# A change to a kernel

A Trainium2 kernel in Tile. Each change is traced through the code before it is run; then its result is given, and at the end why.

## The inputs

From the reference program:

~~~python
kernel_name = 'mk_conv_preact_d2_conv_nchw32_4fd965'
def setup_inputs(seed: int = 0):
    np.random.seed(seed)
    _w = jnp.asarray
    def _rec_inputs():
        import jax
        import jax.numpy as jnp
        _gk = jax.random.key(seed)
        x = -0.00033 + 1 * jax.random.normal(jax.random.fold_in(_gk, 1), (8, 32, 252, 252), jnp.float32)
        return x
    x = _rec_inputs()
    def _L0_conv_setup():
        import jax, jax.numpy as jnp
        import numpy as np
        key = jax.random.key(seed)
        k1, k2 = jax.random.split(key)
        x = jax.random.normal(k1, (8, 32, 252, 252), dtype=jnp.float32)
        weight = jax.random.normal(k2, (32, 32, 5, 5), dtype=jnp.float32)
        return {'x': x, 'weight': weight}
    _L0_conv_all = _L0_conv_setup()
    _L0_conv_in = {k: v for k, v in _L0_conv_all.items() if k in ('weight', )}
    del _L0_conv_all
    def _L1_conv_setup():
        import jax, jax.numpy as jnp
        import numpy as np
        key = jax.random.key(seed)
        k1, k2 = jax.random.split(key)
        x = jax.random.normal(k1, (8, 32, 252, 252), dtype=jnp.float32)
        weight = jax.random.normal(k2, (32, 32, 5, 5), dtype=jnp.float32)
        return {'x': x, 'weight': weight}
    _L1_conv_all = _L1_conv_setup()
    _L1_conv_in = {k: v for k, v in _L1_conv_all.items() if k in ('weight', )}
    del _L1_conv_all
    return {
        "x": x,
        "L0_conv_weight": _L0_conv_in["weight"],
        "L1_conv_weight": _L1_conv_in["weight"],
    }
~~~

## The kernel

This version passes the check below.

~~~python
from contextlib import ExitStack
import concourse.bass as bass
import concourse.tile as tile
from concourse import mybir
from concourse.masks import make_identity
from concourse._compat import with_exitstack
F32 = mybir.dt.float32
BF16 = mybir.dt.bfloat16
AF = mybir.ActivationFunctionType
ALU = mybir.AluOpType
AX = mybir.AxisListType
E = mybir.EngineType
P = 128
Q = 32
EPS = 1e-5
SLOT = 15.3
@with_exitstack
def tile_conv_preact_x2(ctx: ExitStack, tc: tile.TileContext, x: bass.AP, w0: bass.AP, w1: bass.AP, out: bass.AP):
    nc = tc.nc
    B, C, H, W = x.shape
    K = w0.shape[1]
    assert (C, K, H, W) == (32, 5, 252, 252)
    NB = H // 2
    NT = 4
    ROWS = 4 * NT
    NCH = 8
    WIN = (NB + 2, NB + 3)
    WOUT = (NB, NB + 1)
    WMAX = WIN[1]
    NPIX = NB * NB
    PIECE = 1134
    NPIECE = NPIX // PIECE
    NU = 6 * 3 * P
    const = ctx.enter_context(tc.tile_pool(name="const", bufs=1))
    xpool = ctx.enter_context(tc.tile_pool(name="xpool", bufs=2))
    spool = ctx.enter_context(tc.tile_pool(name="spool", bufs=2))
    ypool = ctx.enter_context(tc.tile_pool(name="ypool", bufs=9))
    tpool = ctx.enter_context(tc.tile_pool(name="tpool", bufs=6))
    vpool = ctx.enter_context(tc.tile_pool(name="vpool", bufs=1))
    cpool = ctx.enter_context(tc.tile_pool(name="cpool", bufs=1))
    wpool = ctx.enter_context(tc.tile_pool(name="wpool", bufs=3))
    opool = ctx.enter_context(tc.tile_pool(name="opool", bufs=2))
    small = ctx.enter_context(tc.tile_pool(name="small", bufs=2))
    dram = ctx.enter_context(tc.tile_pool(name="dram", bufs=1, space=bass.MemoryType.DRAM))
    psum = ctx.enter_context(tc.tile_pool(name="psum", bufs=2, space=bass.MemoryType.PSUM))
    psum_sums = ctx.enter_context(tc.tile_pool(name="psum_sums", bufs=1, space=bass.MemoryType.PSUM))
    V, A, G, T, S = nc.vector, nc.scalar, nc.gpsimd, nc.tensor, nc.sync
    stt = V.scalar_tensor_tensor
    table = []
    def at(t: float, fn, *args, **kw):
        table.append((t, len(table), fn, args, kw))
    sums13 = psum_sums.tile([P, 2, 512], F32, tag="sums13", name="sums13")
    sums05 = psum_sums.tile([P, 2, 512], F32, tag="sums05", name="sums05")
    def quad(cp: int, rp: int) -> slice:
        q = 2 * cp + rp
        return slice(q * Q, (q + 1) * Q)
    quads = [(cp, rp) for cp in range(2) for rp in range(2)]
    halves = [slice(0, 64), slice(64, 128)]
    def runs(rows):
        got = []
        for i, r in enumerate(rows):
            if got and r == got[-1][1] + 2 * got[-1][2]:
                got[-1][2] += 1
            else:
                got.append([i, r, 1])
        return got
    def image_row(r: int) -> int:
        if r < 0:
            return -r if r == -1 else 0
        return {252: 250, 253: 249, 254: 2, 255: 3, 256: 3}.get(r, r)
    xs, xtail = {}, {}
    def load(b: int, c: int, lo: int, n: int):
        if lo == ROWS:
            xtail[b] = small.tile([P, 2, 256], F32, tag="xtail", name=f"xtail_{b}")
        elif lo == 0:
            xs[b, c] = xpool.tile([P, ROWS, 256], F32, tag="xs", name=f"xs_{b}_{c}")
        t = xtail[b] if lo == ROWS else xs[b, c][:, lo : lo + n]
        q0 = c * ROWS + lo
        for cp, rp in quads:
            rows = [image_row(2 * (q0 + i) - 3 + rp) for i in range(n)]
            for i, r, m in runs(rows):
                S.dma_start(t[quad(cp, rp), i : i + m, 1 - cp : 1 - cp + W], x[b, :, r : r + 2 * m - 1 : 2, :])
    def borders(b: int, c: int, lo: int, n: int):
        t = xtail[b] if lo == ROWS else xs[b, c][:, lo : lo + n]
        G.tensor_copy(t[0:64, :, 0:255:254], t[0:64, :, 2:251:248])
        G.tensor_copy(t[64:128, :, 252:253], t[64:128, :, 250:251])
        G.tensor_copy(t[64:128, :, 254:255], t[64:128, :, 2:3])
    def parts(b: int, c: int):
        if b == 0 and c < 2:
            return (((0, 10), (10, 6)), ((0, 2), (2, 6), (8, 8)))[c]
        return ((0, 8), (8, 8)) + (((ROWS, 2),) if c == NCH - 1 else ())
    ident = const.tile([P, P], F32, tag="ident", name="ident")
    member = const.tile([P, C // 2], F32, tag="member", name="member")
    member2 = const.tile([P, C // 2], F32, tag="member2", name="member2")
    avg = {}
    coef = const.tile([P, 2], F32, tag="coef", name="coef")
    eye = const.tile([P, Q], F32, tag="eye", name="eye")
    resid = const.tile([P, 6, Q], F32, tag="resid", name="resid")
    def matrices():
        avg_yy = const.tile([P, 4, C // 2, 2], F32, tag="avg_yy", name="avg_yy")
        avg_sy = const.tile([P, 4, C // 2, 2], F32, tag="avg_sy", name="avg_sy")
        avg_ss = const.tile([P, C // 2, 8], F32, tag="avg_ss", name="avg_ss")
        V.tensor_reduce(member, ident.rearrange("p (g j) -> p g j", j=8), axis=AX.X, op=ALU.add)
        for q in range(4):
            for e in range(2):
                G.tensor_scalar(avg_sy[:, q, :, e], member, 1.0 / 8, None, ALU.mult)
        for j in range(8):
            G.tensor_scalar(avg_ss[:, :, j], member, 1.0 / 8, None, ALU.mult)
        V.tensor_reduce(member2, ident.rearrange("p (q g e) -> p g q e", q=4, e=2), axis=AX.XY, op=ALU.add)
        for q in range(4):
            for e in range(2):
                G.tensor_scalar(avg_yy[:, q, :, e], member2, 1.0 / 8, None, ALU.mult)
        avg["yy"] = avg_yy.rearrange("p q g e -> p (q g e)")
        avg["sy"] = avg_sy.rearrange("p q g e -> p (q g e)")
        avg["ss"] = avg_ss.rearrange("p g j -> p (g j)")
        for i, v in enumerate((1.0, 6.0)):
            V.memset(coef[:, i : i + 1], v)
    def open_sums():
        for bank in (sums13, sums05):
            for e in range(2):
                for q in range(4):
                    T.matmul(bank[:, e, q * P : (q + 1) * P], ident, ident, start=(q == 0), stop=True, skip_group_check=True)
    GR = ((0.25, -1 / 6, -1 / 6, 1 / 24, 1 / 24, 0.0), (0.0, -1 / 6, 1 / 6, 1 / 12, -1 / 12, 0.0))
    def residual():
        V.tensor_reduce(eye, ident.rearrange("p (q o) -> p o q", o=Q), axis=AX.X, op=ALU.add)
        for cp, rp in quads:
            for k in range(6):
                G.tensor_scalar(resid[quad(cp, rp), k, :], eye[quad(cp, rp), :], GR[1 - rp][k], None, ALU.mult)
    stats, norm = {}, {}
    def begin_sums(b: int, l: int):
        n = (NPIECE, NCH)[l]
        stats[b, l] = (
            small.tile([P, 2, n], F32, tag=f"acc{l}", name=f"acc_{b}_{l}"),
            small.tile([P, 1], F32, tag=f"negk{l}", name=f"negk_{b}_{l}"),
        )
    def first_sum(b: int, l: int, i: int, n: int, src, junk, reduce: bool = False):
        if i == 0:
            begin_sums(b, l)
        acc, negk = stats[b, l]
        if reduce:
            V.tensor_reduce(acc[:, 0, i : i + 1], src, axis=AX.X, op=ALU.add)
        else:
            A.activation(junk, src, AF.Identity, accum_out=acc[:, 0, i : i + 1])
        if i == 0:
            A.activation(negk, acc[:, 0, 0:1], AF.Copy, scale=-1.0 / n)
    def second_sum(b: int, l: int, i: int, src, junk):
        acc, negk = stats[b, l]
        A.activation(junk, src, AF.Square, bias=negk, accum_out=acc[:, 1, i : i + 1])
    def root_table():
        t = small.tile([P, 1], F32, tag="std", name="std_first")
        A.activation(t, coef[:, 0:1], AF.Sqrt)
    pieces = {}
    def load_piece(b: int, i: int):
        src = x[b].rearrange("ch h w -> (ch h w)").rearrange("(p n) -> p n", p=P)
        if b == 0:
            t = ypool.tile([P, PIECE], F32, tag="y", name=f"st_{b}_{i}")
        else:
            t = spool.tile([P, PIECE], F32, tag="st", name=f"st_{b}_{i}")
        S.dma_start(t, src[:, i * PIECE : (i + 1) * PIECE])
        pieces[b, i] = t
    def piece_sum(b: int, i: int, reduce: bool = False):
        first_sum(b, 0, i, PIECE, pieces[b, i], pieces[b, i], reduce)
    def piece_squares(b: int, i: int, reduce: bool = False):
        t = pieces[b, i]
        junk = vpool.tile([P, PIECE], BF16, tag="junk", name=f"junk_{b}_{i}") if reduce else t
        second_sum(b, 0, i, t, junk)
    def piece_sums(t: float, b: int, i: int, reduce: bool = False, late: float = 0):
        at(t + late, piece_sum, b, i, reduce)
        at(t, piece_squares, b, i, reduce)
    def tiny(name: str, b: int, l: int, n: int = 1):
        return small.tile([P, n], F32, tag=name, name=f"{name}_{b}_{l}")
    chain = {}
    def moments(b: int, l: int):
        acc, negk = stats.pop((b, l))
        tot = tiny("tot", b, l, 2)
        V.tensor_reduce(tot, acc, axis=AX.X, op=ALU.add)
        mv = tiny("mv", b, l, 2)
        V.tensor_scalar(mv, tot, 1.0 / NPIX, None, ALU.mult)
        dk = tiny("dk", b, l)
        V.tensor_add(dk, mv[:, 0:1], negk)
        nvar = tiny("nvar", b, l)
        stt(nvar, dk, dk, mv[:, 1:2], ALU.mult, ALU.subtract)
        chain[b, l] = [mv, nvar]
    spare = []
    def group_mean(b: int, l: int):
        mv = chain[b, l][0]
        pm = spare[-1][:, 1, 509:511]
        T.matmul(pm[:, 0:1], avg[("ss", "yy")[l]], mv[:, 0:1], start=True, stop=True)
        if l == 0:
            T.matmul(pm[:, 1:2], avg["sy"], mv[:, 0:1], start=True, stop=True)
        chain[b, l].append(pm)
    def deviations(b: int, l: int):
        mv, nvar, pm = chain[b, l]
        n = 2 - l
        mean = tiny("mean", b, l, 2)
        V.tensor_copy(mean[:, 0:n], pm[:, 0:n])
        m = tiny(f"means{l}", b, l, 2)
        V.tensor_scalar(m, coef, mean[:, n - 1 : n], None, ALU.mult)
        dev = tiny("dev", b, l)
        V.tensor_sub(dev, mv[:, 0:1], mean[:, 0:1])
        sq = tiny("sq", b, l)
        stt(sq, dev, dev, nvar, ALU.mult, ALU.subtract)
        norm[b, l] = [None, m]
        chain[b, l] = [sq]
    def group_var(b: int, l: int):
        pv = spare[-1][:, 1, 511:512]
        T.matmul(pv, avg[("sy", "yy")[l]], chain[b, l][0], start=True, stop=True)
        chain[b, l] = [pv]
    def variance(b: int, l: int):
        var = tiny("var", b, l)
        V.tensor_scalar(var, chain[b, l][0], EPS, None, ALU.add)
        std = tiny("std", b, l)
        A.activation(std, var, AF.Sqrt)
        chain[b, l] = [var, std]
    def inverse(b: int, l: int):
        var, std = chain.pop((b, l))
        inv = tiny("inv", b, l)
        V.reciprocal(inv, std)
        fix = tiny("fix", b, l)
        V.tensor_mul(fix, inv, inv)
        V.tensor_mul(fix, fix, var)
        V.tensor_scalar(fix, fix, -0.5, 1.5, ALU.mult, ALU.add)
        rstd = tiny(f"rstd{l}", b, l)
        V.tensor_mul(rstd, inv, fix)
        norm[b, l][0] = rstd
    def finish_stats(t: float, b: int, l: int):
        for dt, fn in (
            (0, moments), (0.9, group_mean), (2.7, deviations), (6.05, group_var), (6.8, variance), (7.8, inverse)
        ):
            at(t + dt, fn, b, l)
    udram, uraw, wraw, scaled = {}, {}, {}, {}
    def load_weights(l: int, eng):
        t = ypool.tile([P, K, K, C], F32, tag="y", name=f"wraw{l}")
        for q in range(4):
            eng.dma_start(t[q * Q : (q + 1) * Q], (w0, w1)[l])
        wraw[l] = t
    def transform_weights(l: int, v):
        blocks = ypool.tile([P, 3, 3, P], F32, tag="y", name=f"blocks{l}")
        v.memset(blocks, 0.0)
        for cp, rp in quads:
            for cq, rq in quads:
                rr = [i for i in range(3) if 0 <= 2 * i - rp + rq < K]
                cc = [i for i in range(3) if 0 <= 2 * i - cp + cq < K]
                a, e = 2 * rr[0] - rp + rq, 2 * cc[0] - cp + cq
                n, m = len(rr), len(cc)
                to = (2 * cq + rq) * Q
                v.tensor_copy(
                    blocks[quad(cp, rp), rr[0] : rr[0] + n, cc[0] : cc[0] + m, to : to + Q],
                    wraw[l][quad(cp, rp), a : a + 2 * n - 1 : 2, e : e + 2 * m - 1 : 2, :],
                )
                yield
        u = wpool.tile([P, 6, 3, P], F32, tag="u", name=f"uraw{l}")
        g2, g1, g0 = (blocks[:, i] for i in range(3))
        for fn, *args in (
            (v.tensor_scalar, u[:, 0], g0, 0.25, None, ALU.mult),
            (v.tensor_copy, u[:, 5], g2),
            (v.tensor_add, u[:, 3], g0, g2),
            (v.tensor_add, u[:, 1], u[:, 3], g1),
            (v.tensor_scalar, u[:, 1], u[:, 1], -1 / 6, None, ALU.mult),
            (v.tensor_sub, u[:, 2], g1, u[:, 3]),
            (v.tensor_scalar, u[:, 2], u[:, 2], 1 / 6, None, ALU.mult),
            (v.tensor_scalar, g2, g2, 4.0, None, ALU.mult),
            (v.tensor_add, g0, g0, g2),
            (v.tensor_scalar, g1, g1, 2.0, None, ALU.mult),
            (v.tensor_add, u[:, 3], g0, g1),
            (v.tensor_scalar, u[:, 3], u[:, 3], 1 / 24, None, ALU.mult),
            (v.tensor_sub, u[:, 4], g0, g1),
            (v.tensor_scalar, u[:, 4], u[:, 4], 1 / 24, None, ALU.mult),
        ):
            fn(*args)
            yield
        uraw[l] = u
        while True:
            yield
    def keep_weights(l: int):
        d = dram.tile([P, NU], F32, tag=f"ud{l}", name=f"ud{l}")
        A.dma_start(d, uraw[l].rearrange("p k c q -> p (k c q)"))
        udram[l] = d
    def fetch_weights(b: int, l: int):
        u = wpool.tile([P, 6, 3, P], F32, tag="u", name=f"u_{b}_{l}")
        S.dma_start(u.rearrange("p k c q -> p (k c q)"), udram[l])
        scaled[b, l] = u
    pairs = (slice(2, 5, 2), slice(1, 4, 2), slice(0, 6, 5))
    def scale_weights(b: int, l: int, nth: int):
        ks = pairs[nth]
        if (b, l) == (0, 0) and nth == 0:
            scaled[b, l] = wpool.tile([P, 6, 3, P], F32, tag="u", name="u_0_0")
        u = scaled[b, l]
        src = uraw[0] if (b, l) == (0, 0) else u
        flat = "p k c q -> p k (c q)"
        A.activation(u[:, ks].rearrange(flat), src[:, ks].rearrange(flat), AF.Copy, scale=norm[b, l][0])
    def add_residual(b: int, l: int, nth: int):
        u, ks = scaled[b, l], pairs[nth]
        for cp, rp in quads:
            to = (2 * (1 - cp) + (1 - rp)) * Q
            dst = u[quad(cp, rp), ks, 1 + cp, to : to + Q]
            V.tensor_add(dst, dst, resid[quad(cp, rp), ks])
    ts = {}
    ytile, ytail = {}, {}
    def transform(t0: float, b: int, l: int, c: int):
        wi = WIN[l]
        got = {}
        def differences(j0: int, j1: int):
            if l == 0:
                t = xs[b, c][:, :, 0:256:2]
                nxt = xs[b, c + 1] if c + 1 < NCH else xtail[b]
                nxt = nxt[:, :, 0:256:2]
            else:
                t = ytile[b, c]
                nxt = ytile[b, c + 1] if c + 1 < NCH else ytail[b]
            if j0 == 0:
                got["v"] = vpool.tile([P, ROWS, wi], F32, tag="v", name=f"v_{b}_{l}_{c}")
                got["u"] = vpool.tile([P, 2, NT, wi], F32, tag="u12", name=f"u12_{b}_{l}_{c}")
            v, u1, u2 = got["v"], got["u"][:, 0], got["u"][:, 1]
            r0, r1 = 4 * j0, min(4 * j1, ROWS - 2)
            k1 = min(j1, NT - 1)
            V.tensor_sub(v[:, r0:r1], t[:, r0 + 2 : r1 + 2], t[:, r0:r1])
            stt(u1[:, j0:j1], t[:, r0 + 1 : 4 * j1 : 4], -4.0, t[:, r0 + 3 : 4 * j1 : 4], ALU.mult, ALU.add)
            stt(u2[:, j0:k1], t[:, r0 + 2 : 4 * k1 : 4], -4.0, t[:, r0 + 4 : 4 * k1 + 1 : 4], ALU.mult, ALU.add)
            if j1 == NT:
                V.tensor_sub(v[:, r1:ROWS], nxt[:, 0:2], t[:, r1:ROWS])
                stt(u2[:, k1], t[:, r1], -4.0, nxt[:, 0], ALU.mult, ALU.add)
        def points24(j0: int, j1: int):
            if j0 == 0:
                t = tpool.tile([P, 2, NT, wi], F32, tag="t", name=f"t24_{b}_{l}_{c}")
                ts[b, l, c] = {0: t}
            t = ts[b, l, c][0]
            got["vt"] = got["v"].rearrange("p (t i) w -> p t i w", i=4)
            vt, j = got["vt"], slice(j0, j1)
            V.tensor_sub(t[:, 0, j], got["u"][:, 1, j], got["u"][:, 0, j])
            stt(t[:, 1, j], vt[:, j, 1], -2.0, vt[:, j, 2], ALU.mult, ALU.add)
        def points13():
            t = tpool.tile([P, 2, NT, wi], F32, tag="t", name=f"t13_{b}_{l}_{c}")
            stt(t[:, 0], got["u"][:, 1], norm[b, l][1][:, 1:2], got["u"][:, 0], ALU.add, ALU.add)
            stt(t[:, 1], got["vt"][:, :, 1], 2.0, got["vt"][:, :, 2], ALU.mult, ALU.add)
            ts[b, l, c][1] = t
        def points05():
            t = tpool.tile([P, NT, 2, wi], F32, tag="t", name=f"t05_{b}_{l}_{c}")
            stt(t, got["vt"][:, :, 0:2], -4.0, got["vt"][:, :, 2:4], ALU.mult, ALU.add)
            ts[b, l, c][2] = t
        for j0, j1 in ((0, 2), (2, 4)) if (b, l, c) == order[0] else ((0, NT),):
            at(t0 + 0.1 * j0, differences, j0, j1)
            at(t0 + (3.6 if j1 - j0 == NT else 0.1 * j1), points24, j0, j1)
        at(t0 + 4.9, points13)
        at(t0 + 6.2, points05)
    def conv(t0: float, b: int, l: int, c: int):
        wo = WOUT[l]
        n = NT * wo
        got = {}
        def product(k: int, j0: int = 0, j1: int = NT):
            which, e = {2: (0, 0), 4: (0, 1), 1: (1, 0), 3: (1, 1), 0: (2, 0), 5: (2, 1)}[k]
            if k == 2 and j0 == 0:
                got["ps"] = psum.tile([P, 2, 512], F32, tag="ps", name=f"ps_{b}_{l}_{c}")
                spare[:] = [got["ps"]]
            ps, u, t = (got["ps"], sums13, sums05)[which], scaled[b, l], ts[b, l, c][which]
            rhs = t[:, :, e] if which == 2 else t[:, e]
            dst = ps[:, e, 0:n].rearrange("p (t w) -> p t w", t=NT)[:, j0:j1]
            for i in range(3):
                T.matmul(
                    dst,
                    u[:, k, 2 - i, :],
                    rhs[:, j0:j1, i : i + wo],
                    start=(which == 0 and i == 0),
                    stop=(i == 2),
                    skip_group_check=(which > 0),
                )
        def rows(a):
            return a.rearrange("p (t w) -> p t w", t=NT)
        def yrow(i: int):
            cols = slice(1, 1 + wo) if l == 0 else slice(0, wo)
            return got["y"][:, i:ROWS:4, cols]
        def seed():
            A.copy(sums13[:, :, 0:n], got["ps"][:, :, 0:n])
        def sums(e: int):
            if e == 0:
                got["s"] = cpool.tile([P, 2, n], F32, tag="s", name=f"s_{b}_{l}_{c}")
                A.activation(got["s"][:, 0], sums13[:, 0, 0:n], AF.Identity, bias=norm[b, l][1][:, 0:1])
            else:
                A.copy(got["s"][:, 1], sums13[:, 1, 0:n])
        def differences(e: int):
            if e == 0:
                got["d"] = cpool.tile([P, 2, n], F32, tag="d", name=f"d_{b}_{l}_{c}")
            stt(got["d"][:, e], got["ps"][:, e, 0:n], -2.0, got["s"][:, e], ALU.mult, ALU.add)
        def outer():
            s, d = got["s"], got["d"]
            V.tensor_add(sums05[:, 0, 0:n], s[:, 0], s[:, 1])
            stt(sums05[:, 1, 0:n], d[:, 1], 8.0, d[:, 0], ALU.mult, ALU.add)
        def inner():
            s, d = got["s"], got["d"]
            got["y"] = ypool.tile([P, ROWS, (WMAX, wo)[l]], F32, tag="y", name=f"y_{b}_{l}_{c}")
            if l == 0:
                ytile[b, c] = got["y"]
            stt(yrow(1), rows(d[:, 1]), 2.0, rows(d[:, 0]), ALU.mult, ALU.add)
            stt(yrow(2), rows(s[:, 1]), 4.0, rows(s[:, 0]), ALU.mult, ALU.add)
        def finish():
            for e, i in ((0, 0), (1, 3)):
                A.copy(yrow(i), rows(sums05[:, e, 0:n]))
        if (b, l, c) == order[0]:
            for j in (0, 2):
                at(t0, product, 2, j, j + 2)
                at(t0, product, 4, j, j + 2)
        else:
            at(t0, product, 2)
            at(t0 + 2.55, product, 4)
        at(t0 + 5.2, seed)
        at(t0 + 10.2, product, 1)
        at(t0 + 12.75, product, 3)
        at(t0 + 12.9, sums, 0)
        at(t0 + 13.7, differences, 0)
        t1 = t0 + SLOT
        at(t1 + 0.1, sums, 1)
        at(t1 + 0.8, differences, 1)
        at(t1 + 1.4, outer)
        at(t1 + 2.7, inner)
        at(t1 + 5.1, product, 0)
        at(t1 + 7.65, product, 5)
        at(t1 + 10.3, finish)
        (keep if l == 0 else store)(t1 + 11.5, b, c, got)
    def keep(t0: float, b: int, c: int, got):
        lo, hi = (1 if c == 0 else 0), (ROWS - 1 if c == NCH - 1 else ROWS)
        def stat(which: int):
            src = got["y"][:, lo:hi, 1 : 1 + NB]
            if which == 0:
                got["junk"] = vpool.tile([P, ROWS, NB], BF16, tag="junk", name=f"junk_{b}_{c}")
                first_sum(b, 1, c, (hi - lo) * NB, src, got["junk"][:, lo:hi])
            else:
                second_sum(b, 1, c, src, got["junk"][:, lo:hi])
        def reflect():
            y, copy = got["y"], A.copy
            copy(y[:, :, 0:1], y[:, :, 1:2])
            copy(y[0:64, :, NB + 1 : NB + 2], y[0:64, :, NB : NB + 1])
            copy(y[64:128, :, NB + 1 : NB + 2], y[64:128, :, NB - 1 : NB])
            copy(y[:, :, NB + 2 : NB + 3], y[:, :, 2:3])
            if c == 0:
                copy(y[:, 0, :], y[:, 1, :])
                t = ytail[b] = small.tile([P, 2, WMAX], F32, tag="ytail", name=f"ytail_{b}")
                copy(t, y[:, 2:4, :])
            if c == NCH - 1:
                for cp in range(2):
                    copy(y[quad(cp, 0), ROWS - 1, :], y[quad(cp, 0), ROWS - 2, :])
                    copy(y[quad(cp, 1), ROWS - 1, :], y[quad(cp, 1), ROWS - 3, :])
        last = c == NCH - 1
        at(t0 + (4.7 if last else 0), reflect)
        at(t0 + (0 if last else 4.6), stat, 0)
        at(t0 + (1.45 if last else 6.6), stat, 1)
    def store(t0: float, b: int, c: int, got):
        def interleave(h: int, s: int):
            if s == 0:
                got["o", h] = opool.tile([P, 4, 2 * WOUT[1]], F32, tag="o", name=f"o_{b}_{c}_{h}")
            for cp in range(2):
                A.copy(got["o", h][halves[s], :, cp::2], got["y"][halves[cp], 8 * h + 4 * s : 8 * h + 4 * s + 4, :])
        def send(h: int):
            o = got.pop(("o", h))
            for s in range(2):
                for rp in range(2):
                    r = 2 * (c * ROWS + 8 * h + 4 * s) - 1 + rp
                    use = [i for i in range(4) if 0 <= r + 2 * i < H]
                    if not use:
                        continue
                    i, m = use[0], len(use)
                    q = 2 * s + rp
                    S.dma_start(
                        out[b, :, r + 2 * i : r + 2 * i + 2 * m - 1 : 2, :], o[q * Q : (q + 1) * Q, i : i + m, 1 : 1 + W]
                    )
        at(t0, interleave, 0, 0)
        at(t0 + 2.2, interleave, 0, 1)
        at(t0 + 3.7, send, 0)
        at(t0 + 4.6, interleave, 1, 0)
        at(t0 + 5.9, interleave, 1, 1)
        at(t0 + 7.4, send, 1)
    order = [(0, 0, c) for c in range(NCH)]
    for k in range((B - 1) * NCH):
        order += [(1 + k // NCH, 0, k % NCH), (k // NCH, 1, k % NCH)]
    order += [(B - 1, 1, c) for c in range(NCH)]
    for n in ((0, 1, 0), (B - 2, 1, NCH - 2)):
        i = order.index(n)
        order[i : i + 2] = order[i + 1], n
    slot = {n: i for i, n in enumerate(order)}
    inputs = [(b, c) for b in range(B) for c in range(NCH)]
    t0 = -100.0
    at(t0, load_weights, 0, A)
    for i in range(5):
        at(t0, load_piece, 0, i)
    at(t0, make_identity, nc, ident)
    at(t0 + 0.55, root_table)
    at(t0 + 0.2, open_sums)
    at(t0 + 0.5, matrices)
    at(t0 + 0.7, residual)
    steps = transform_weights(0, V)
    for i in range(32):
        at(t0 + 2, next, steps)
    for i in range(NPIECE):
        piece_sums(t0 + 2 * i + 5, 0, i, i % 2 == 1)
        if i + 4 < NPIECE and i:
            at(t0 + 2 * i + 5.5, load_piece, 0, i + 4)
    t0 = -60.0
    for i in range(2):
        for part in parts(*inputs[i]):
            at(t0 + i, load, *inputs[i], *part)
            at(t0 + i + 0.5, borders, *inputs[i], *part)
    at(t0 + 2, load_weights, 1, S)
    t0 = -20.0
    at(t0, lambda: spare.append(psum.tile([P, 2, 512], F32, tag="ps", name="ps_first")))
    finish_stats(t0, 0, 0)
    transform(t0 + 8.6, *order[0])
    for j in range(3):
        at(t0 + 8.5 + j / 10, scale_weights, 0, 0, j)
        at(t0 + (9.3, 12, 14)[j], add_residual, 0, 0, j)
    for part in parts(*inputs[2]):
        at(t0 + 16, load, *inputs[2], *part)
        at(t0 + 23, borders, *inputs[2], *part)
    at(t0 + 16, keep_weights, 0)
    steps = transform_weights(1, G)
    for i in range(32):
        at(8.0 + i // 5 * SLOT, next, steps)
    at(8 * SLOT, keep_weights, 1)
    for i, (b, l, c) in enumerate(order):
        t0 = i * SLOT
        conv(t0, b, l, c)
        if i + 1 < len(order):
            transform(t0 + 4.2, *order[i + 1])
            nb, nl, ncx = order[i + 1]
            k = inputs.index((nb, ncx)) + 2
            if nl == 0 and k < len(inputs):
                for part in parts(*inputs[k]):
                    at(t0 + 6.8, load, *inputs[k], *part)
                    at(t0 + 17.0, borders, *inputs[k], *part)
        if l == 0 and b + 1 < B:
            if c == 0:
                at(t0 + 1.0, load_piece, b + 1, 0)
                at(t0 + 1.0, load_piece, b + 1, 1)
            if c < NPIECE // 2:
                for j in range(2):
                    p = 2 * c + j
                    t = t0 + (1.5 * j if b == 0 else j * SLOT) + (13.7 if b + c == 0 else 6.5)
                    if b == 0 and p:
                        piece_sums(t, b + 1, p, True, 5.2 if c else 0)
                    else:
                        piece_sums(t, b + 1, p)
                    if p + 2 < NPIECE:
                        at(t + (7.8 if b == 0 else 2.8), load_piece, b + 1, p + 2)
            if c == 2:
                at(t0 + 14, fetch_weights, b + 1, 0)
            if c == NCH - 1:
                finish_stats(t0 + 4.1, b + 1, 0)
                for j in range(3):
                    at(t0 + (13.0, SLOT + 0.9, SLOT + 2)[j], scale_weights, b + 1, 0, j)
                    at(t0 + (14.6, SLOT + 4, SLOT + 4)[j], add_residual, b + 1, 0, j)
        if l == 0 and c == NCH - 1:
            t0 += SLOT
            at(t0 + 10.5, fetch_weights, b, 1)
            finish_stats(t0 + SLOT + 4.1, b, 1)
            for j in range(3):
                at(t0 + SLOT + (13.0, SLOT + 0.9, SLOT + 2)[j], scale_weights, b, 1, j)
                at(t0 + SLOT + (14.6, SLOT + 4, SLOT + 4)[j], add_residual, b, 1, j)
    with tc.manual_schedule(engines={E.PE, E.DVE, E.Activation, E.Pool, E.SP}):
        for _, _, fn, args, kw in sorted(table, key=lambda e: e[:2]):
            fn(*args, **kw)
_OUTS = [((8, 32, 252, 252), "float32")]
def kernel(**inputs):
    import numpy as _np
    import concourse.bacc as _bacc
    import concourse.tile as _tile
    from concourse import mybir as _mybir
    from concourse.bass_utils import run_bass_kernel_spmd as _run
    laid = {
        "x": _np.ascontiguousarray(inputs["x"]),
        "L0_conv_weight": _np.ascontiguousarray(_np.transpose(inputs["L0_conv_weight"], (1, 2, 3, 0))),
        "L1_conv_weight": _np.ascontiguousarray(_np.transpose(inputs["L1_conv_weight"], (1, 2, 3, 0))),
    }
    nc = _bacc.Bacc("TRN2", target_bir_lowering=False, num_devices=1)
    arrays, args = {}, []
    for name, a in laid.items():
        arrays[f"in_{name}_dram"] = a
        args.append(nc.dram_tensor(f"in_{name}_dram", a.shape, _mybir.dt.from_np(a.dtype), kind="ExternalInput").ap())
    for i, (shape, dtype) in enumerate(_OUTS):
        dt = _mybir.dt.from_np(_np.dtype(dtype))
        args.append(nc.dram_tensor(f"out_{i}_dram", shape, dt, kind="ExternalOutput").ap())
    with _tile.TileContext(nc) as tc:
        tile_conv_preact_x2(tc, *args)
    r = _run(nc, [arrays], core_ids=[0])
    got = tuple(r.results[0][f"out_{i}_dram"] for i in range(len(_OUTS)))
    return got[0]
~~~

## The check

Each version is built for the chip and then run in the instruction-level simulator with its race detector on. The run must end, and the outputs must be finite and agree with the reference within bounds. A version can fail by a data race, a semaphore race, a deadlock, NaN or inf, wrong values, a read of memory that it has not written, or a refusal by the build. The simulator fills memory that was never written with NaN and refuses most reads of bytes that still belong to an earlier tile. Tile gives a tile its slot at its first write; tiles of one tag take their slots in the order in which the code first writes them, while other ready work may be reordered; a deadlock over slots is found when the kernel is built. The race detector takes semaphore waits and drains, with what follows from them, as order. Queue order serves between TensorE's matmuls and transposes, except in the row-tile case below; on another engine it does not order a compute instruction's write after an earlier compute instruction's read, whatever the distance. It also counts as data races, when nothing orders them, two engines on one PSUM bank and 32-partition quadrant, reads included; two matmuls from different row tiles of one tiling mode into one bank and quadrant; and two Pool instructions in which different Q7 cores both read or both write the same 16 partitions, the cores being counted from each operand's start partition. A wait on an engine's compute instruction covers its earlier compute instructions. Most reads of SBUF or PSUM bytes last written under another tensor's name are refused, padding included.

## Change 1, to the kernel above

~~~diff
--- before.py
+++ after.py
@@ -76,19 +76,22 @@
             xs[b, c] = xpool.tile([P, ROWS, 256], F32, tag="xs", name=f"xs_{b}_{c}")
         t = xtail[b] if lo == ROWS else xs[b, c][:, lo : lo + n]
         q0 = c * ROWS + lo
-        for cp, rp in quads:
+        for rp in range(2):
             rows = [image_row(2 * (q0 + i) - 3 + rp) for i in range(n)]
             for i, r, m in runs(rows):
-                S.dma_start(t[quad(cp, rp), i : i + m, 1 - cp : 1 - cp + W], x[b, :, r : r + 2 * m - 1 : 2, :])
+                S.dma_start(t[quad(0, rp), i : i + m, 1 : 1 + W], x[b, :, r : r + 2 * m - 1 : 2, :])
     def borders(b: int, c: int, lo: int, n: int):
         t = xtail[b] if lo == ROWS else xs[b, c][:, lo : lo + n]
         G.tensor_copy(t[0:64, :, 0:255:254], t[0:64, :, 2:251:248])
-        G.tensor_copy(t[64:128, :, 252:253], t[64:128, :, 250:251])
-        G.tensor_copy(t[64:128, :, 254:255], t[64:128, :, 2:3])
+        G.tensor_copy(t[0:64, :, 253:254], t[0:64, :, 251:252])
+        G.tensor_copy(t[0:64, :, 255:256], t[0:64, :, 3:4])
+    def even_columns(b: int, c: int, lo: int, n: int):
+        t = xtail[b] if lo == ROWS else xs[b, c][:, lo : lo + n]
+        A.copy(t[64:128, :, 0:256:2], t[0:64, :, 1:256:2])
     def parts(b: int, c: int):
         if b == 0 and c < 2:
-            return (((0, 10), (10, 6)), ((0, 2), (2, 6), (8, 8)))[c]
-        return ((0, 8), (8, 8)) + (((ROWS, 2),) if c == NCH - 1 else ())
+            return (((0, 10), (10, 6)), ((0, 2), (2, 14)))[c]
+        return ((0, ROWS),) + (((ROWS, 2),) if c == NCH - 1 else ())
     ident = const.tile([P, P], F32, tag="ident", name="ident")
     member = const.tile([P, C // 2], F32, tag="member", name="member")
     member2 = const.tile([P, C // 2], F32, tag="member2", name="member2")
@@ -441,8 +444,8 @@
                     copy(y[quad(cp, 1), ROWS - 1, :], y[quad(cp, 1), ROWS - 3, :])
         last = c == NCH - 1
         at(t0 + (4.7 if last else 0), reflect)
-        at(t0 + (0 if last else 4.6), stat, 0)
-        at(t0 + (1.45 if last else 6.6), stat, 1)
+        at(t0 + (0 if last else 6.0), stat, 0)
+        at(t0 + (1.45 if last else 10.1 if b == 0 else 8.0), stat, 1)
     def store(t0: float, b: int, c: int, got):
         def interleave(h: int, s: int):
             if s == 0:
@@ -498,6 +501,10 @@
         for part in parts(*inputs[i]):
             at(t0 + i, load, *inputs[i], *part)
             at(t0 + i + 0.5, borders, *inputs[i], *part)
+            if i == 0:
+                at(-11.6 + part[0] / 40, even_columns, *inputs[i], *part)
+            else:
+                at(-11.3 if part[0] == 0 else 0.9, even_columns, *inputs[i], *part)
     at(t0 + 2, load_weights, 1, S)
     t0 = -20.0
     at(t0, lambda: spare.append(psum.tile([P, 2, 512], F32, tag="ps", name="ps_first")))
@@ -509,6 +516,7 @@
     for part in parts(*inputs[2]):
         at(t0 + 16, load, *inputs[2], *part)
         at(t0 + 23, borders, *inputs[2], *part)
+        at(SLOT + 0.9, even_columns, *inputs[2], *part)
     at(t0 + 16, keep_weights, 0)
     steps = transform_weights(1, G)
     for i in range(32):
@@ -524,21 +532,22 @@
             if nl == 0 and k < len(inputs):
                 for part in parts(*inputs[k]):
                     at(t0 + 6.8, load, *inputs[k], *part)
-                    at(t0 + 17.0, borders, *inputs[k], *part)
+                    at(t0 + 15.4, borders, *inputs[k], *part)
+                    at(t0 + SLOT + 0.9, even_columns, *inputs[k], *part)
         if l == 0 and b + 1 < B:
             if c == 0:
-                at(t0 + 1.0, load_piece, b + 1, 0)
-                at(t0 + 1.0, load_piece, b + 1, 1)
+                at(t0 + 1 - (SLOT if b else 0), load_piece, b + 1, 0)
+                at(t0 + 1 - (SLOT if b else 0), load_piece, b + 1, 1)
             if c < NPIECE // 2:
                 for j in range(2):
                     p = 2 * c + j
-                    t = t0 + (1.5 * j if b == 0 else j * SLOT) + (13.7 if b + c == 0 else 6.5)
+                    t = t0 + (j * 5.6 if b == 0 else j * SLOT) + (13.7 if b + c == 0 else 8.2)
                     if b == 0 and p:
-                        piece_sums(t, b + 1, p, True, 5.2 if c else 0)
+                        piece_sums(t, b + 1, p, True, (3.5, 0.5)[j] if c else 0)
                     else:
                         piece_sums(t, b + 1, p)
                     if p + 2 < NPIECE:
-                        at(t + (7.8 if b == 0 else 2.8), load_piece, b + 1, p + 2)
+                        at(t + (5.0 if b == 0 else 2.8), load_piece, b + 1, p + 2)
             if c == 2:
                 at(t0 + 14, fetch_weights, b + 1, 0)
             if c == NCH - 1:
~~~

### Trace

1. The hunks in order.
 - `load`: loops only over `rp`, filling `t[quad(0, rp), ..., 1 : 1 + W]`. Partitions 64-127 of `xs`/`xtail` lose their DMA.
 - `borders`: the two copies on `t[64:128]` become copies on `t[0:64]`, columns 253 and 255.
 - New `even_columns`: `A.copy(t[64:128, :, 0:256:2], t[0:64, :, 1:256:2])`.
 - `parts`: (0,1) becomes (0,2),(2,14), and later chunks become one part of 16 rows.
 - `keep`: `stat` times move to 6.0 and to 10.1 or 8.0 (tag `junk`, 1 slot).
 - Schedule, inputs 0 and 1: `even_columns` at -11.6 + lo/40 for input 0; at -11.3 and 0.9 for input 1.
 - Schedule, input 2: `even_columns` at `SLOT + 0.9`.
 - Main loop: `borders` at t0+15.4, `even_columns` at t0+SLOT+0.9.
 - Piece loads and sums are retimed (tags `st`, `junk`).

2. Values of the layout. The old cp=1 quads loaded x column j at tile column j, so even column 2i held x[2i], column 252 held x[250] and column 254 held x[2]. The new lower half holds x[j] at column j+1. The copy takes column 2i+1, which is x[2i]. For i=126, column 253 is a copy of 251, x[250]. For i=127, column 255 is a copy of 3, x[2]. Both slices have 128 elements. Lower columns 0 and 254 still come from 2 and 250. Readers take `[:, :, 0:256:2]` only, so the unwritten odd columns of 64-127 are never read. The arithmetic is right.

3. Is the operand legal? ScalarE reads SBUF at partition 0 and writes at 64, 64 partitions each, the same shape on both sides. The passing `interleave` also crosses halves with `A.copy`, and the Trainium skill's SBUF page only asks that partitions come from dim 0. Source and destination are disjoint partitions. The Pool copies in `borders` all stay on partitions 0-63, columns 0/254, 253 and 255: they write distinct bytes and read loaded ones, but the cores of the second and third both write partitions 0-15 and so on, as the old pair on 64-127 did. These operands all start at partition 0, so the same Q7 core writes each group in both, and their bytes do not overlap.

4. Input 0. `transform(t0 + 8.6, *order[0])` with t0=-20 starts at -11.4. `differences(0, 2)` reads `t[2:10]`, `t[0:8]` and single rows up to 8, so rows 0-9. Part (0,10) is copied at -11.6. `differences(2, 4)` runs at -11.2 and reads rows 8-15 and `nxt[:, 0:2]` of `xs[0, 1]`. Part (10,6) is copied at -11.6+0.25=-11.35, and input 1's part (0,2) at -11.3. Every byte is written earlier in table order.

5. Input 1, rows 2-15, is copied at 0.9. The transform of `order[1]`=(0,0,1) is issued in loop trip i=0 by `transform(t0 + 4.2, *order[i + 1])`, at 4.2. For `t = xs[0, 1]` that closes.

6. The same transform at 4.2 also needs `nxt = xs[b, c + 1]`, which is `xs[0, 2]`, input 2. It is not `order[0]`, so `at(t0 + 0.1 * j0, differences, j0, j1)` runs once with (0, 4) at 4.2. There j1 == NT, so `V.tensor_sub(v[:, r1:ROWS], nxt[:, 0:2], t[:, r1:ROWS])` and `stt(u2[:, k1], t[:, r1], -4.0, nxt[:, 0], ...)` read rows 0-1 of `xs[0, 2]` on all 128 partitions. Who wrote them by then? With t0=-20, `load` of input 2 is at -4 and `borders` at 3.0, both now on partitions 0-63. The only writer of partitions 64-127 is `at(SLOT + 0.9, even_columns, *inputs[2], *part)`, at 15.3+0.9=16.2.

7. Might that 16.2 be replaced or preceded by another copy of input 2? In the main loop, trip i=0 gives k = index(0,1)+2 = 3, so the loop handles inputs 3 and up. Nothing else copies input 2. Is the time relative to t0? The call uses the absolute `SLOT + 0.9`, while its neighbours use `t0 + 16` and `t0 + 23`. The table is sorted on that time and run in that order, so the reader at 4.2 is written into the program before the writer at 16.2. Tile draws its dependencies from that order: the copy becomes a write after the read and cannot serve it.

8. What do those bytes hold? `xs` has two slots; input 2 takes input 0's after the differences at -11.2. Partitions 64-127, even columns, were last written by `even_columns` of input 0 under the name `xs_0_0`. The read under `xs_0_2` is therefore of another tile's bytes, which the simulator refuses. No schedule changes this.

9. Later inputs. Input 3: load at 6.8, borders at 15.4, copy at 16.2, read as `nxt` at 15.3+4.2=19.5. It closes. For a middle trip i, the copy at t0+16.2 precedes the next transform at t0+19.5. The tail part is copied at the same time as the last chunk. Only input 2 is misplaced, one slot late.

10. Slot cycles that the build would find first? `xs_0_3` loads at 6.8, after the difference reads of `xs_0_1` at 4.2, and its copies end at 0.9. `junk`: the last chunk apart, `stat` 0 falls at 2.2 and `stat` 1 at 6.3 into a slot for b=0 (8.0 instead of 10.1 otherwise), while the main loop's piece squares with reduce come at 8.2 and 13.8, or 4.0 in slot 1, before the first `stat`. The pairs do not interleave. Pieces: for p=2, t=23.5, sum at 27.0, reload at 28.5, so each reload follows its readers. For b>=1 the early loads come one slot before, after the last sums of the previous image. No cycle is found.

11. Weighing: layout, operands and slots hold; the one certain fault is the read of `xs_0_2` partitions 64-127 at 4.2, before their only writer at 16.2. It is met near the first slot on every schedule. The build has no evident reason to stop it. The forecast is a read refused as another tile's bytes.

Verdict before the run: it reads memory that it has not written, or goes out of bounds (chance of passing: 3 in 100).

### Result

The version read memory that it had not written, or went out of bounds.

~~~text
RuntimeError: Attempt to read data for sbuf tensor xs_0_2_386 (id: 64) accessed memory that's potentially conflicting with
  - xs_0_0_285 (line 76, id: 42)
~~~

## Trying a fix

Steps 6 to 8 found it: `differences` of order[1] at 4.2 reads rows of `xs_0_2` as `nxt`, while `even_columns` of input 2 waits until 16.2. Partitions 64-127 therefore still hold bytes named `xs_0_0`. The copy must come after `borders` at 3.0 and before 4.2.

~~~diff
--- before.py
+++ after.py
@@ -517,5 +517,5 @@
         at(t0 + 16, load, *inputs[2], *part)
         at(t0 + 23, borders, *inputs[2], *part)
-        at(SLOT + 0.9, even_columns, *inputs[2], *part)
+        at(t0 + 23, even_columns, *inputs[2], *part)
     at(t0 + 16, keep_weights, 0)
     steps = transform_weights(1, G)
~~~

With t0 = -20 the copy falls at 3.0, directly after `borders` of the same part because equal times keep entry order, and before the reads at 4.2. The copy waits only on the load at -4 and on those Pool copies, so it adds no slot cycle. Later inputs are copied at 0.9 of the slot in which they are first read at 4.2. The remaining risk is a hidden fault in the retimed pieces or `junk`, whose orders appear to close. Chance of passing: 88 in 100.

The patched version passed the check.

The run confirms that the copy at 3.0 suffices for the check; the version was not run on a chip. It cures the fault, because the read at 4.2 now gets chunk 2's rows. The Scalar queue now handles all 16 rows before `seed` at 5.2, although `nxt` needs two. In the forecast, "copied at 0.9 of the slot in which they are first read" fails for input (1,3): its copy comes two slots earlier. It also fails for input (1,0) and for most inputs from (1,4) on, whose copies come one slot or more before the slot of their first read; all of these copies still precede their readers.

## Why change 1 failed

The table is executed in sorted time order and dependencies follow it, so a copy entered after its reader becomes a write after the read and cannot supply it. The order comes from the code's `sorted(table, key=lambda e: e[:2])`; the refusal of a read of another tile's bytes comes from the check's statement. Before the change, `load` wrote all four quads at -4 and `borders` the edge columns at 3.0, both before the read. By the code, a chip would feed chunk 0's old rows into chunk 1's transform and give wrong values (not run).

The trace in hindsight. Steps 6 to 8 decided it and hold. Recounted: 0 + 4.2, 15.3 + 0.9, borders at -20 + 23 = 3.0, and input 3 copied at 16.2 before 19.5 all hold. The patched version settles the doubts of steps 3 and 10: the cross-partition `A.copy`, the Pool border copies and the retimed `junk` and piece slots remain in it and pass the check.

To carry over. When a tile's DMA fill is replaced by a later copy, compare that copy's place in the issue order with every reader, including the previous chunk's read of the next tile's first rows; check hand-scheduled early trips separately from the loop.
